# A change to a kernel

A Trainium2 kernel in Tile. Each change is traced through the code before it is run; then its result is given, and at the end why.

## The reference

~~~python
import numpy as np
import jax
import jax.numpy as jnp
def _softmax(x, axis=-1):
    return jax.nn.softmax(x, axis=axis)
def _gelu(x):
    return jax.nn.gelu(x, approximate=True)
def _silu(x):
    return jax.nn.silu(x)
def _sigmoid(x):
    return jax.nn.sigmoid(x)
def _layernorm(x, axis=-1, eps=1e-5):
    m = jnp.mean(x, axis=axis, keepdims=True)
    v = jnp.var(x, axis=axis, keepdims=True)
    return (x - m) / jnp.sqrt(v + eps)
def _scatter_add(tgt, idx, src, axis=0):
    return tgt.at[idx].add(src)
def _segment_sum(src, seg, n):
    return jax.ops.segment_sum(src, seg, n)
kernel_name = 'mk_conv_preact_d2_conv_nchw256_f8a961'
def setup_inputs(seed: int = 0):
    np.random.seed(seed)
    _w = jnp.asarray
    def _rec_inputs():
        import jax
        import jax.numpy as jnp
        _gk = jax.random.key(seed)
        x = -0.0002928 + 1 * jax.random.normal(jax.random.fold_in(_gk, 1), (4, 256, 64, 64), jnp.float32)
        return x
    x = _rec_inputs()
    def _L0_conv_setup():
        import jax, jax.numpy as jnp
        import numpy as np
        from jax import lax
        NUM_HEADS = 8
        HEAD_DIM = 32
        DIM = NUM_HEADS * HEAD_DIM
        SR = 2
        B, H, W = (4, 64, 64)
        key = jax.random.key(seed)
        ks = jax.random.split(key, 6)
        x = jax.random.normal(ks[0], (B, DIM, H, W), dtype=jnp.float32)
        Wq = jax.random.normal(ks[1], (DIM, DIM), dtype=jnp.float32) * (1.0 / np.sqrt(DIM))
        Wk = jax.random.normal(ks[2], (DIM, DIM, SR, SR), dtype=jnp.float32) * (1.0 / np.sqrt(DIM * SR * SR))
        Wv = jax.random.normal(ks[3], (DIM, DIM, SR, SR), dtype=jnp.float32) * (1.0 / np.sqrt(DIM * SR * SR))
        rel_h = jax.random.normal(ks[4], (1, NUM_HEADS, HEAD_DIM, 1, H // SR), dtype=jnp.float32)
        rel_w = jax.random.normal(ks[5], (1, NUM_HEADS, HEAD_DIM, W // SR, 1), dtype=jnp.float32)
        return {'x': x, 'Wq': Wq, 'Wk': Wk, 'Wv': Wv, 'rel_h': rel_h, 'rel_w': rel_w}
    _L0_conv_all = _L0_conv_setup()
    _L0_conv_in = {k: v for k, v in _L0_conv_all.items() if k in ('Wq', 'Wk', 'Wv', 'rel_h', 'rel_w', )}
    del _L0_conv_all
    def _L1_conv_setup():
        import jax, jax.numpy as jnp
        import numpy as np
        from jax import lax
        DIM = 256
        NUM_HEADS = 8
        AREA = 4
        HEAD_DIM = DIM // NUM_HEADS
        def _conv1x1(x, w, b):
            return jnp.einsum('bchw,oc->bohw', x, w) + b[None, :, None, None]
        def _dwconv7(x, w, b):
            y = lax.conv_general_dilated(x, w, window_strides=(1, 1), padding=[(3, 3), (3, 3)], dimension_numbers=('NCHW', 'OIHW', 'NCHW'), feature_group_count=x.shape[1])
            return y + b[None, :, None, None]
        key = jax.random.key(seed)
        ks = jax.random.split(key, 7)
        B, C, H, W = (4, DIM, 64, 64)
        x = jax.random.normal(ks[0], (B, C, H, W), dtype=jnp.float32)
        s = 0.02
        w_qkv = jax.random.normal(ks[1], (3 * C, C), dtype=jnp.float32) * s
        b_qkv = jnp.zeros((3 * C,), dtype=jnp.float32)
        w_pe = jax.random.normal(ks[2], (C, 1, 7, 7), dtype=jnp.float32) * s
        b_pe = jnp.zeros((C,), dtype=jnp.float32)
        w_proj = jax.random.normal(ks[3], (C, C), dtype=jnp.float32) * s
        b_proj = jnp.zeros((C,), dtype=jnp.float32)
        return {'x': x, 'w_qkv': w_qkv, 'b_qkv': b_qkv, 'w_pe': w_pe, 'b_pe': b_pe, 'w_proj': w_proj, 'b_proj': b_proj}
    _L1_conv_all = _L1_conv_setup()
    _L1_conv_in = {k: v for k, v in _L1_conv_all.items() if k in ('w_qkv', 'b_qkv', 'w_pe', 'b_pe', 'w_proj', 'b_proj', )}
    del _L1_conv_all
    return {
        "x": x,
        "L0_conv_Wq": _L0_conv_in["Wq"],
        "L0_conv_Wk": _L0_conv_in["Wk"],
        "L0_conv_Wv": _L0_conv_in["Wv"],
        "L0_conv_rel_h": _L0_conv_in["rel_h"],
        "L0_conv_rel_w": _L0_conv_in["rel_w"],
        "L1_conv_w_qkv": _L1_conv_in["w_qkv"],
        "L1_conv_b_qkv": _L1_conv_in["b_qkv"],
        "L1_conv_w_pe": _L1_conv_in["w_pe"],
        "L1_conv_b_pe": _L1_conv_in["b_pe"],
        "L1_conv_w_proj": _L1_conv_in["w_proj"],
        "L1_conv_b_proj": _L1_conv_in["b_proj"],
    }
def reference(x, L0_conv_Wq, L0_conv_Wk, L0_conv_Wv, L0_conv_rel_h, L0_conv_rel_w, L1_conv_w_qkv, L1_conv_b_qkv, L1_conv_w_pe, L1_conv_b_pe, L1_conv_w_proj, L1_conv_b_proj):
    import jax
    import jax.numpy as jnp
    def _L0_conv_ref(x, Wq, Wk, Wv, rel_h, rel_w):
        import jax, jax.numpy as jnp
        import numpy as np
        from jax import lax
        NUM_HEADS = 8
        HEAD_DIM = 32
        DIM = NUM_HEADS * HEAD_DIM
        SR = 2
        B, H, W = (4, 64, 64)
        b, c, h, w = x.shape
        nh, hd = (NUM_HEADS, HEAD_DIM)
        scale = hd ** (-0.5)
        dn = ('NCHW', 'OIHW', 'NCHW')
        q = jnp.einsum('oc,bchw->bohw', Wq, x).reshape(b, nh, hd, h * w)
        k = lax.conv_general_dilated(x, Wk, window_strides=(SR, SR), padding='VALID', dimension_numbers=dn).reshape(b, nh, hd, -1)
        v = lax.conv_general_dilated(x, Wv, window_strides=(SR, SR), padding='VALID', dimension_numbers=dn).reshape(b, nh, hd, -1)
        attn = jnp.einsum('bhdn,bhdm->bhnm', q, k)
        pos = (rel_h + rel_w).reshape(nh, hd, -1)
        attn = attn + jnp.einsum('bhdn,hdm->bhnm', q, pos)
        attn = jax.nn.softmax(attn * scale, axis=-1)
        out = jnp.einsum('bhdm,bhnm->bhdn', v, attn).reshape(b, c, h, w)
        return out
    def _L1_conv_ref(x, w_qkv, b_qkv, w_pe, b_pe, w_proj, b_proj):
        import jax, jax.numpy as jnp
        import numpy as np
        from jax import lax
        DIM = 256
        NUM_HEADS = 8
        AREA = 4
        HEAD_DIM = DIM // NUM_HEADS
        def _conv1x1(x, w, b):
            return jnp.einsum('bchw,oc->bohw', x, w) + b[None, :, None, None]
        def _dwconv7(x, w, b):
            y = lax.conv_general_dilated(x, w, window_strides=(1, 1), padding=[(3, 3), (3, 3)], dimension_numbers=('NCHW', 'OIHW', 'NCHW'), feature_group_count=x.shape[1])
            return y + b[None, :, None, None]
        B, C, H, W = x.shape
        N = H * W
        nh, hd, area = (NUM_HEADS, HEAD_DIM, AREA)
        Na = N // area
        Ba = B * area
        qkv = _conv1x1(x, w_qkv, b_qkv)
        qkv = qkv.reshape(B, 3 * C, N).transpose(0, 2, 1)
        qkv = qkv.reshape(Ba, Na, nh, 3, hd)
        q = qkv[:, :, :, 0, :]
        k = qkv[:, :, :, 1, :]
        v = qkv[:, :, :, 2, :]
        scale = jnp.asarray(hd, x.dtype) ** (-0.5)
        attn = jnp.einsum('bihd,bjhd->bhij', q, k) * scale
        attn = jax.nn.softmax(attn, axis=-1)
        out = jnp.einsum('bhij,bjhd->bihd', attn, v)
        out = out.reshape(B, N, C)
        v_full = v.reshape(B, N, C)
        out = out.reshape(B, H, W, C).transpose(0, 3, 1, 2)
        v_full = v_full.reshape(B, H, W, C).transpose(0, 3, 1, 2)
        out = out + _dwconv7(v_full, w_pe, b_pe)
        return _conv1x1(out, w_proj, b_proj)
    def _gn(v, G=32, eps=1e-5):
        B_, C_, H_, W_ = v.shape
        g = v.reshape(B_, G, C_ // G, H_, W_)
        m = jnp.mean(g, axis=(2, 3, 4), keepdims=True)
        s = jnp.var(g, axis=(2, 3, 4), keepdims=True)
        return ((g - m) / jnp.sqrt(s + eps)).reshape(v.shape)
    def _ln_c(v, eps=1e-6):
        m = jnp.mean(v, axis=1, keepdims=True)
        s = jnp.var(v, axis=1, keepdims=True)
        return (v - m) / jnp.sqrt(s + eps)
    def _ln_t(v, eps=1e-5):
        m = jnp.mean(v, axis=-1, keepdims=True)
        s = jnp.var(v, axis=-1, keepdims=True)
        return (v - m) / jnp.sqrt(s + eps)
    def _to_tokens(v):
        B_, C_, H_, W_ = v.shape
        return v.reshape(B_, C_, H_ * W_).transpose(0, 2, 1)
    def _from_tokens(t, like):
        B_, C_, H_, W_ = like.shape
        return t.transpose(0, 2, 1).reshape(B_, C_, H_, W_)
    x = x + _L0_conv_ref(_gn(x), L0_conv_Wq, L0_conv_Wk, L0_conv_Wv, L0_conv_rel_h, L0_conv_rel_w)
    x = x + _L1_conv_ref(_gn(x), L1_conv_w_qkv, L1_conv_b_qkv, L1_conv_w_pe, L1_conv_b_pe, L1_conv_w_proj, L1_conv_b_proj)
    return x
~~~

## The kernel

This version passes the check below. Parts that the changes do not touch are left out, as marked.

~~~python
from contextlib import ExitStack
import concourse.bass as bass
import concourse.tile as tile
from concourse import mybir
from concourse.masks import make_identity
from concourse._compat import with_exitstack
FP = mybir.dt.float32
I32 = mybir.dt.int32
AF = mybir.ActivationFunctionType
ALU = mybir.AluOpType
AX = mybir.AxisListType
P = 128
B, C, HH, WW = 4, 256, 64, 64
N = HH * WW
CT = C // P
NH, HD = 8, 32
NAREA = 4
TA = N // NAREA
RA = HH // NAREA
MK = 1024
NKT = MK // P
CH = 512
NCH = N // CH
RC = CH // WW
HALO = 3
PW = WW + 2 * HALO
RP = RA + 2 * HALO
NTAP = 49
EPS = 1e-5
SCALE = HD ** -0.5
MAX_STEPS = [[0, 1], [2, 3], [4], [5], [6], [7], [], []]
LIMIT = 1e25
BLOCKS = [("A", 0), ("A", 1), ("B", 0), ("A", 2), ("B", 1), ("A", 3), ("B", 2), ("B", 3)]
UNITS = 2 * NCH
# ... lines 35 to 46 left out
    wpe: bass.AP,
    bpe: bass.AP,
    wproj: bass.AP,
    bproj: bass.AP,
    out: bass.AP,
    bad: bass.AP,
):
    nc = tc.nc
    V, S, G, T = nc.vector, nc.scalar, nc.gpsimd, nc.tensor
    const = ctx.enter_context(tc.tile_pool(name="const", bufs=1))
    pool = ctx.enter_context(tc.tile_pool(name="work", bufs=1))
    psum = ctx.enter_context(tc.tile_pool(name="psum", bufs=1, space=bass.MemoryType.PSUM))
    dram = ctx.enter_context(tc.tile_pool(name="dram", bufs=1, space=bass.MemoryType.DRAM))
# ... lines 60 to 70 stand in the diff
        xc = chunk_tile(f"{name}_{b}_{c}")
        nc.sync.dma_start(xc, xv[b][:, :, c * CH : (c + 1) * CH])
        return xc
    first = [load_chunk(0, c, "xs") for c in range(4)]
    wq0_sb = const.tile([P, CT, C], FP, name="wq0_sb")
    wk0_sb = const.tile([P, CT, 4, C], FP, name="wk0_sb")
    wv0_sb = const.tile([P, CT, 4, C], FP, name="wv0_sb")
    wqkv_sb = const.tile([P, CT, 3, C], FP, name="wqkv_sb")
    wp_sb = const.tile([P, CT, C], FP, name="wp_sb")
    S.dma_start(wk0_sb, wk0.rearrange("(t p) k o -> p t k o", p=P))
    S.dma_start(wv0_sb, wv0.rearrange("(t p) k o -> p t k o", p=P))
    S.dma_start(wq0_sb, wq0.rearrange("(t p) o -> p t o", p=P))
    relh_sb = const.tile([P, CT, 32], FP, name="relh_sb")
    relw_sb = const.tile([P, CT, 32], FP, name="relw_sb")
    S.dma_start(relh_sb, relh.rearrange("(t p) j -> p t j", p=P))
    S.dma_start(relw_sb, relw.rearrange("(t p) j -> p t j", p=P))
    G.dma_start(wqkv_sb, wqkv.rearrange("(t p) k o -> p t k o", p=P))
    G.dma_start(wp_sb, wproj.rearrange("(t p) o -> p t o", p=P))
    wpe_sb = const.tile([P, CT, NTAP], FP, name="wpe_sb")
    G.dma_start(wpe_sb, wpe.rearrange("(t p) k -> p t k", p=P))
    bqkv_sb = const.tile([P, 3, CT], FP, name="bqkv_sb")
    G.dma_start(bqkv_sb, bqkv.rearrange("k (t p) -> p k t", p=P))
    bpe_sb = const.tile([P, CT], FP, name="bpe_sb")
    G.dma_start(bpe_sb, bpe.rearrange("(t p) -> p t", p=P))
    bproj_sb = const.tile([P, CT], FP, name="bproj_sb")
    G.dma_start(bproj_sb, bproj.rearrange("(t p) -> p t", p=P))
    bpv_sb = const.tile([P, CT], FP, name="bpv_sb")
    V.tensor_add(bpv_sb, bpe_sb, bqkv_sb[:, 2, :])
    gmat = const.tile([P, P // 8, 8], FP, name="gmat")
    G.memset(gmat, 0.125)
    G.affine_select(
        out=gmat, in_=gmat, compare_op=ALU.is_ge, fill=0.0, base=0,
        pattern=[[-8, P // 8], [0, 8]], channel_multiplier=1,
    )
    G.affine_select(
        out=gmat, in_=gmat, compare_op=ALU.is_ge, fill=0.0, base=7,
# ... lines 107 to 110 left out
    G.memset(neghalf, -0.5)
    ones = const.tile([P, P], FP, name="ones")
    G.memset(ones, 1.0)
    eps = const.tile([P, 1], FP, name="eps")
    G.memset(eps, EPS)
    sums = const.tile([P, 2, len(BLOCKS) * UNITS], FP, name="sums")
    def ps_pair(name):
        return psum.tile([P, 2, CH], FP, tag="s", name=name, bufs=3)
    plan = {}
    def at(g, j, f):
        g, j = g + int(j // NKT), int(j % NKT)
        plan.setdefault((g, j), []).append(f)
    stats, norms = {}, {}
    def stats_of(key):
        if key not in stats:
            stats[key] = pool.tile([P, CT, NCH, 6], FP, tag="st", name=f"st_{key[0]}{key[1]}", bufs=3)
        return stats[key]
    def plan_norm(key, g, j):
        name = f"{key[0]}{key[1]}"
        made = {}
        def aggregate():
            for tag, cols in (("mv", 2), ("gmean", 1), ("dev", 1), ("gvar", 1), ("rstd", 1)):
                shape = [P, CT, cols] if cols > 1 else [P, CT]
                made[tag] = pool.tile(shape, FP, tag=tag, name=f"{tag}_{name}", bufs=3)
            norms[key] = made["gmean"], made["rstd"]
            mv = made["mv"]
            for t in range(CT):
                V.bn_aggr(out=mv[:, t, :], in_=stats[key][:, t].rearrange("p c s -> p (c s)"))
        def means():
            mv, mean, dev = made["mv"], made["gmean"], made["dev"]
            ps = ps_pair(f"gm_{name}")[:, 0, :CT]
            T.matmul(ps, lhsT=gmat, rhs=mv[:, :, 0], start=True, stop=True)
            S.copy(mean, ps)
            V.tensor_sub(dev, mv[:, :, 0], mean)
            V.tensor_mul(dev, dev, dev)
            V.tensor_add(dev, dev, mv[:, :, 1])
        def variances():
            ps = ps_pair(f"gv_{name}")[:, 0, :CT]
            T.matmul(ps, lhsT=gmat, rhs=made["dev"], start=True, stop=True)
            S.activation(made["gvar"], ps, AF.Identity, bias=eps)
            G.tensor_tensor(made["rstd"], made["gvar"], neghalf, ALU.pow)
        at(g, j, aggregate)
        at(g, j + 1, means)
        at(g, j + 3, variances)
    def normalize(key, dst, src, t):
        mean, rstd = norms[key]
        V.tensor_scalar(dst, src, mean[:, t : t + 1], rstd[:, t : t + 1], ALU.subtract, ALU.mult)
    qs, ks, vs, atts = {}, {}, {}, {}
    def k_tile(key):
        ks[key] = pool.tile([P, MK], FP, tag="k", name="k_" + "_".join(map(str, key)), bufs=4)
        return ks[key]
    def v_tile(key):
        vs[key] = pool.tile([P, NKT, C], FP, tag="v", name="v_" + "_".join(map(str, key)), bufs=2)
# ... lines 164 to 170 stand in the diff
            T.matmul(
                pairs[h // 2][:, h % 2, :], lhsT=k[rows, j * P : (j + 1) * P], rhs=q[rows, :],
                start=True, stop=True,
            )
# ... lines 175 to 205 stand in the diff
            nc.sync.dma_start(recs.rearrange("h (q n) -> (h q) n", n=CH // HD), few[:, 1, :])
# ... lines 207 to 215 stand in the diff
        return atts[key]
    def plan_a(b, u, prep):
        key = ("A", b)
        areas = {}
        seen = {}
        def look(c):
            seen[c] = first[c] if b == 0 and c < len(first) else load_chunk(b, c, "xs")
        def add_stats(c):
            for t in range(CT):
# ... lines 225 to 240 stand in the diff
            ps = ps_pair(f"k0ps_{b}_{a}_{qd}")[:, 0, :256]
            for n in range(8):
                t, i, w = n // 4, n // 2 % 2, n % 2
                T.matmul(
                    ps, lhsT=wk0_sb[:, t, 2 * i + w, qd * P : (qd + 1) * P],
                    rhs=taps[a][:, t, i, w], start=(n == 0), stop=(n == 7),
                )
            S.copy(ks["A", b, qd][:, a * 256 : (a + 1) * 256], ps)
        def add_position(qd):
            k = ks["A", b, qd].rearrange("p (i j) -> p i j", j=32)
            V.tensor_add(k, k, relh_sb[:, qd : qd + 1, :].to_broadcast([P, 32, 32]))
            V.tensor_add(k, k, relw_sb[:, qd, :].unsqueeze(2).to_broadcast([P, 32, 32]))
        def make_v(a, m):
            if a == 0 and m == 0:
                v_tile(key)
            ps = ps_pair(f"v0ps_{b}_{a}_{m}")[:, 0, :C]
            for n in range(8):
                t, i, w = n // 4, n // 2 % 2, n % 2
                T.matmul(
                    ps, lhsT=taps[a][:, t, i, w, m * P : (m + 1) * P],
                    rhs=wv0_sb[:, t, 2 * i + w, :], start=(n == 0), stop=(n == 7),
                )
            S.copy(vs[key][:, 2 * a + m, :], ps)
        for c in range(NCH):
            at(prep + c // 2, 4 * (c % 2), lambda c=c: look(c))
            at(prep + c // 2, 4 * (c % 2) + 3, lambda c=c: add_stats(c))
        plan_norm(key, prep + 4, 1)
        for a in range(NAREA):
            g = u - NAREA + a
            at(g - 1, 2, lambda a=a: load(a))
            at(g - 1, 5, lambda a=a: make_taps(a))
            for qd in range(2):
                at(g, 1 + 2 * qd, lambda a=a, qd=qd: make_k(a, qd))
            for m in range(2):
                at(g, 5 + 2 * m, lambda a=a, m=m: make_v(a, m))
        for qd in range(2):
# ... lines 277 to 310 stand in the diff
                lambda n=n: qs["A", b, n // 2][:, n % 2, :],
                lambda n=n: ks["A", b, n % 2],
                lambda: vs[key],
                lambda n=n: att_of(("A", b, n // 2)),
            )
            for n in range(UNITS)
        ]
    def plan_b(b, u):
        key = ("B", b)
        hs = {}
        def load(a):
            hs[a] = pool.tile([P, CT, TA], FP, tag="h", name=f"h1_{b}_{a}", bufs=3)
            for half in range(2):
                nc.sync.dma_start(hs[a][:, :, half * CH : (half + 1) * CH], xmid[b][2 * a + half])
        def norm(a):
            for t in range(CT):
                normalize(key, hs[a][:, t, :], hs[a][:, t, :], t)
        def make_k(a, qd):
            k = k_tile(("B", b, a, qd))
            ps = ps_pair(f"k1ps_{b}_{a}_{qd}")
            for half in range(2):
                for t in range(CT):
                    T.matmul(
                        ps[:, half, :], lhsT=wqkv_sb[:, t, 1, qd * P : (qd + 1) * P],
                        rhs=hs[a][:, t, half * CH : (half + 1) * CH], start=(t == 0), stop=(t == CT - 1),
                    )
            S.activation(
                k.rearrange("p (h n) -> p h n", h=2), ps, AF.Identity, bias=bqkv_sb[:, 1, qd : qd + 1]
            )
        def make_v(a, half):
            if half == 0:
                v_tile(("B", b, a))
            ps = ps_pair(f"v1ps_{b}_{a}_{half}").rearrange("p k (m c) -> p (k m) c", m=2)
            for m in range(4):
                kt = 4 * half + m
                for t in range(CT):
                    T.matmul(
                        ps[:, m, :], lhsT=hs[a][:, t, kt * P : (kt + 1) * P],
                        rhs=wqkv_sb[:, t, 2, :], start=(t == 0), stop=(t == CT - 1),
                    )
            S.copy(vs["B", b, a][:, 4 * half : 4 * half + 4, :], ps)
        def make_q(c):
            qs["B", b, c] = pool.tile([P, 2, CH], FP, tag="q", name=f"q1_{b}_{c}", bufs=2)
            ps = ps_pair(f"q1ps_{b}_{c}")
            for qd in range(2):
                for t in range(CT):
                    T.matmul(
                        ps[:, qd, :], lhsT=wqkv_sb[:, t, 0, qd * P : (qd + 1) * P],
# ... lines 359 to 361 left out
            for qd in range(2):
                S.activation(
                    qs["B", b, c][:, qd, :], ps[:, qd, :], AF.Identity, bias=bqkv_sb[:, 0, qd : qd + 1]
                )
        for a in range(NAREA):
            g = u + 4 * a
            at(g - 6, 3, lambda a=a: load(a))
            at(g - 5, 2, lambda a=a: norm(a))
            for qd in range(2):
                at(g - 4, 1 + 4 * qd, lambda a=a, qd=qd: make_k(a, qd))
            for half in range(2):
                at(g - 2 - half, 1, lambda a=a, half=half: make_v(a, 1 - half))
        for c in range(NCH):
            at(u + 2 * c - 1, 4, lambda c=c: make_q(c))
        rest = {}
        def load_rest(c):
            cv = chunk_tile(f"cv_{b}_{c}")
            xm = chunk_tile(f"xm_{b}_{c}")
            nc.sync.dma_start(cv, conv[b][c])
            nc.sync.dma_start(xm, xmid[b][c])
            rest[c] = cv, xm
        def add_conv(c):
            G.tensor_tensor(rest[c][0], rest[c][0], atts["B", b, c], ALU.add)
        def project(c):
            cv, xm = rest[c]
            ps = ps_pair(f"ops_{b}_{c}")
            for to in range(CT):
                for t in range(CT):
                    T.matmul(
                        ps[:, to, :], lhsT=wp_sb[:, t, to * P : (to + 1) * P], rhs=cv[:, t, :],
                        start=(t == 0), stop=(t == CT - 1),
                    )
            for to in range(CT):
                S.activation(cv[:, to, :], ps[:, to, :], AF.Identity, bias=bproj_sb[:, to : to + 1])
        def finish(c):
            cv, xm = rest.pop(c)
            V.tensor_add(xm, xm, cv)
# ... lines 399 to 408 stand in the diff
                lambda n=n: qs["B", b, n // 2][:, n % 2, :],
                lambda n=n: ks["B", b, n // 4, n % 2],
                lambda n=n: vs["B", b, n // 4],
                lambda n=n: att_of(("B", b, n // 2)),
# ... lines 413 to 491 stand in the diff
        u = i * UNITS
# ... lines 493 to 508 stand in the diff
    for g, j in sorted(k for k in plan if k[0] < 0):
        do(g, j)
    engines = mybir.EngineType
# ... lines 512 to 537 stand in the diff
    V.tensor_reduce(least, within, AX.X, ALU.min)
    ps = ps_pair("count")[0:1, 0, 0:1]
    T.matmul(ps, lhsT=least, rhs=ones[:, 0:1], start=True, stop=True)
    V.tensor_scalar(bad, ps, -1.0, float(P), ALU.mult, ALU.add)
class PairUnit:
    def __init__(self, group, qd, s):
        self.group, self.qd, self.s = group, qd, s
@with_exitstack
def general_path(
    ctx: ExitStack,
    tc: tile.TileContext,
    x: bass.AP,
    wq0: bass.AP,
# ... lines 551 to 561 left out
):
    nc = tc.nc
    V, S, G, T = nc.vector, nc.scalar, nc.gpsimd, nc.tensor
    const = ctx.enter_context(tc.tile_pool(name="gconst", bufs=1))
    pool = ctx.enter_context(tc.tile_pool(name="gwork", bufs=1))
    psum = ctx.enter_context(tc.tile_pool(name="gpsum", bufs=1, space=bass.MemoryType.PSUM))
    xv = x.rearrange("b (t p) n -> b p t n", p=P)
    ov = out.rearrange("b (t p) n -> b p t n", p=P)
    def load_x(b):
        tiles = []
        for a in range(NAREA):
            xt = pool.tile([P, CT, TA], FP, tag="x", name=f"x_{a}", bufs=5)
            nc.sync.dma_start(xt, xv[bass.ds(b, 1)].rearrange("o p t n -> p (o t) n")[:, :, a * TA : (a + 1) * TA])
            tiles.append(xt)
        return tiles
    wq0_sb = const.tile([P, CT, C], FP, name="wq0_sb")
    wk0_sb = const.tile([P, CT, 4, C], FP, name="wk0_sb")
    wv0_sb = const.tile([P, CT, 4, C], FP, name="wv0_sb")
    wqkv_sb = const.tile([P, CT, 3, C], FP, name="wqkv_sb")
    wp_sb = const.tile([P, CT, C], FP, name="wp_sb")
    S.dma_start(wk0_sb, wk0.rearrange("(t p) k o -> p t k o", p=P))
    S.dma_start(wv0_sb, wv0.rearrange("(t p) k o -> p t k o", p=P))
    S.dma_start(wq0_sb, wq0.rearrange("(t p) o -> p t o", p=P))
# ... lines 585 to 590 left out
    wpe_sb = const.tile([P, CT, 49], FP, name="wpe_sb")
    G.dma_start(wpe_sb, wpe.rearrange("(t p) k -> p t k", p=P))
    bqkv_sb = const.tile([P, 3, CT], FP, name="bqkv_sb")
# ... lines 594 to 617 left out
    def ps_small(name):
        return psum.tile([P, CH], FP, tag="m", name=name, bufs=1)
    def ps_wide(name):
        return psum.tile([P, 2, CH], FP, tag="s", name=name, bufs=3)
# ... lines 622 to 651 left out
    def normed(xtiles, mean, rstd, r0, r1, name):
        h = pool.tile([P, CT, RP * WW], FP, tag="h", name=f"h_{name}", bufs=2)
        for a in range(NAREA):
            lo, hi = max(r0, a * RA), min(r1, (a + 1) * RA)
# ... lines 656 to 679 left out
    def spread_heads(tiles, cols, ps, bias):
        for i in range(4):
            dst = tiles[i % 2][64 * (i // 2) : 64 * (i // 2) + 32, cols]
            rows = slice(32 * i, 32 * i + 32)
# ... lines 684 to 689 left out
    def project_heads(tiles, cols, w, h, hcols, bias, name, wide=False):
        ps = ps_any(name, wide)
# ... lines 692 to 695 left out
        qt, half = n // 2, n % 2
# ... lines 697 to 709 left out
        V.tensor_reduce(u.nm, u.mx, AX.X, ALU.max, negate=True)
    def max_rows(u):
        ps = ps_small("nm_rows")
# ... lines 713 to 720 left out
    def probs(u, kt):
        s = ps_wide("s_exp")
        for i in range(2):
            rows = slice(64 * i, 64 * i + 33)
# ... lines 725 to 729 left out
        S.activation(p, s, AF.Exp, scale=SCALE)
        return p
    def weighted(u, av, kt, p):
        for i in range(2):
            T.matmul(
                av[64 * i : 64 * i + 64, :], lhsT=u.v[:, kt, 2 * u.qd + i, u.s : u.s + 2, :],
                rhs=p[:, i, :], start=(kt == 0), stop=(kt == NKT - 1),
            )
    def divide(u, av):
        rc = pool.tile([P, CH], FP, tag="rc", name="rc", bufs=2)
        for i in range(2):
            o = slice(64 * i + 32 * u.s, 64 * i + 32 * u.s + 32)
            d = slice(64 * i + 32 - 32 * u.s, 64 * i + 64 - 32 * u.s)
            V.reciprocal(rc[o, :], av[d, :])
            row = 32 * (u.s + 2 * i)
            V.tensor_mul(u.att[row : row + 32, u.qd, :], av[o, :], rc[o, :])
    def attend(groups, side):
        units = [PairUnit(g, g % 2, s) for g in range(len(groups)) for s in range(2)]
# ... lines 748 to 755 left out
        for ui, u in enumerate(units):
            nx = units[ui + 1] if ui + 1 < len(units) else None
            u.v, u.att = u.v_of(), u.att_of()
            av = psum.tile([P, CH], FP, tag="av", name="av", bufs=1)
            todo = side.get(ui, [])
            done = 0
            before = None
            for j in range(NKT):
# ... lines 764 to 775 left out
                before = p
# ... lines 777 to 784 left out
    def layer0(b, xs):
# ... lines 786 to 792 left out
        for a in range(NAREA):
            h = pool.tile([P, CT, RP * WW], FP, tag="h", name=f"h_0kv_{a}", bufs=2)
            taps = h[:, :, :TA].rearrange("p t (u w n) -> p t u w n", u=2, w=2)
            pixels = xs[a].rearrange("p t (i u j w) -> p t u w i j", u=2, w=2, j=32)
# ... lines 797 to 802 left out
            for qd in range(2):
# ... lines 804 to 813 left out
                for i in range(4):
                    rows = slice(32 * i, 32 * i + 32)
                    dst = ks[qd][i % 2][64 * (i // 2) : 64 * (i // 2) + 32, a * 256 : (a + 1) * 256]
# ... lines 817 to 844 left out
        def add_residual(c):
            a, half = c // 2, c % 2
            xc = xs[a][:, :, half * CH : (half + 1) * CH]
            G.tensor_tensor(xc, xc, atts[c], ALU.add)
        def finish(c):
            add_stats(st1, xs[c // 2], c // 2, c % 2)
# ... lines 851 to 868 left out
    def layer1(b, xs, st):
# ... lines 870 to 885 left out
        def make_k(a, qd, half, wide=False):
# ... lines 887 to 908 left out
        def make_pad(a, t):
            r0, r1 = rows_of(a)
            pad = pool.tile([P, RP, PW], FP, tag=f"pad{t}", name=f"pad_{a}_{t}", bufs=1)
            pads[a, t] = pad
            G.memset(pad, 0.0)
            for lo in range(r0, r1, 8):
                hi = min(lo + 8, r1)
# ... lines 916 to 923 left out
                at = lo - (a * RA - HALO)
# ... lines 925 to 929 left out
        def tap(a, n):
            dy, dx = n // 7, n % 7
            if n == 0:
                for t in range(CT):
                    accs[a, t] = pool.tile([P, TA], FP, tag=f"acc{t}", name=f"acc_{a}_{t}", bufs=1)
            src = [pads[a, t][:, dy : dy + RA, dx : dx + WW] for t in range(CT)]
            acc = [accs[a, t].rearrange("p (r w) -> p r w", w=WW) for t in range(CT)]
            w = [wpe_sb[:, t, n : n + 1] for t in range(CT)]
            if n == 0:
                V.tensor_scalar(acc[0], src[0], w[0], bpe_sb[:, 0:1], ALU.mult, ALU.add)
                S.activation(acc[1], src[1], AF.Identity, bias=bpe_sb[:, 1:2], scale=w[1])
                return
            V.scalar_tensor_tensor(acc[0], src[0], w[0], acc[0], ALU.mult, ALU.add)
            tmp = pool.tile([P, TA], FP, tag="tmp", name="tmp", bufs=2)
            S.activation(tmp.rearrange("p (r w) -> p r w", w=WW), src[1], AF.Copy, scale=w[1])
            G.tensor_tensor(accs[a, 1], accs[a, 1], tmp, ALU.add)
# ... lines 946 to 949 left out
        def finish(a, half):
            cols = slice(half * CH, (half + 1) * CH)
            for t in range(CT):
                acc = accs[a, t][:, cols]
                G.tensor_tensor(acc, acc, atts[2 * a + half][:, t, :], ALU.add)
            o = att_tile(f"o_{a}_{half}")
            for to in range(CT):
                ps = ps_small(f"ops_{a}_{half}_{to}")
                for t in range(CT):
                    T.matmul(
                        ps, lhsT=wp_sb[:, t, to * P : (to + 1) * P], rhs=accs[a, t][:, cols],
                        start=(t == 0), stop=(t == CT - 1),
                    )
                V.scalar_tensor_tensor(
                    o[:, to, :], ps, bproj_sb[:, to : to + 1], xs[a][:, to, cols], ALU.add, ALU.add
                )
            nc.sync.dma_start(
                ov[bass.ds(b, 1)].rearrange("o p t n -> p (o t) n")[:, :, a * TA + half * CH : a * TA + (half + 1) * CH], o
            )
# ... lines 969 to 997 left out
        for half in range(2):
# ... lines 999 to 1003 left out
        for half in range(2):
# ... lines 1005 to 1008 left out
def two_attention_layers(tc: tile.TileContext, *args: bass.AP):
    nc = tc.nc
    with tc.tile_pool(name="verdict", bufs=1) as pool:
# ... lines 1012 to 1021 left out
):
# ... lines 1023 to 1041 left out
    args = [
        nc.dram_tensor(f"in_{k}", v.shape, mybir.dt.from_np(v.dtype), kind="ExternalInput").ap()
        for k, v in given.items()
    ]
    args.append(nc.dram_tensor("out_0", (B, C, N), FP, kind="ExternalOutput").ap())
# ... lines 1047 to 1050 left out
~~~

## The check

Each version is built for the chip and then run in the instruction-level simulator with its race detector on. The run must end, and the outputs must be finite and agree with the reference within bounds. A version can fail by a data race, a semaphore race, a deadlock, NaN or inf, wrong values, a read of memory that it has not written, or a refusal by the build. The simulator fills memory that was never written with NaN and refuses most reads of bytes that still belong to an earlier tile. Tile gives a tile its slot at its first write; tiles of one tag take their slots in the order in which the code first writes them, while other ready work may be reordered; a deadlock over slots is found when the kernel is built.

## Change 1, to the kernel above

~~~diff
--- before.py
+++ after.py
@@ -60,11 +60,8 @@
     xv = x.rearrange("b (t p) n -> b p t n", p=P)
     ov = out.rearrange("b (t p) n -> b p t n", p=P)
     xmid = [[dram.tile([P, CT, CH], FP, name=f"xmid_{b}_{c}") for c in range(NCH)] for b in range(B)]
+    vals = [[dram.tile([P, CT, CH], FP, name=f"vals_{b}_{c}") for c in range(NCH)] for b in range(B)]
     conv = [[dram.tile([P, CT, CH], FP, name=f"conv_{b}_{c}") for c in range(NCH)] for b in range(B)]
-    def load_area(b, a):
-        xa = pool.tile([P, CT, TA], FP, tag="xa", name=f"xa_{b}_{a}", bufs=1)
-        nc.sync.dma_start(xa, xv[b][:, :, a * TA : (a + 1) * TA])
-        return xa
     def chunk_tile(name):
         return pool.tile([P, CT, CH], FP, tag="chunk", name=name, bufs=7)
     def load_chunk(b, c, name):
@@ -164,7 +161,7 @@
         return vs[key]
     def scores(unit, j):
         q, k = unit[1](), unit[2]()
-        p = [pool.tile([P, 2, CH], FP, tag="p", name="p", bufs=5) for _ in range(2)]
+        p = [pool.tile([P, 2, CH], FP, tag="p", name="p", bufs=10) for _ in range(2)]
         pairs = [ps_pair("s"), ps_pair("s")]
         for h in range(4):
             rows = slice(HD * h, HD * h + HD)
@@ -175,31 +172,34 @@
         for i in range(2):
             S.activation(p[i], pairs[i], AF.Exp, scale=SCALE)
         return p
-    def weighted(unit, j, p, sums_ps):
-        av, den = sums_ps
+    def weighted(unit, j, p, av):
         v = unit[3]()
         for h in range(4):
             T.matmul(
                 av[HD * h : HD * h + HD, :], lhsT=v[:, j, unit[0] * P + HD * h : unit[0] * P + HD * h + HD],
                 rhs=p[h // 2][:, h % 2, :], start=(j == 0), stop=(j == NKT - 1),
             )
+    def add_up(p, q):
+        G.dma_start(p[0], q[0], accum_op=ALU.add)
+        V.tensor_add(p[1], p[1], q[1])
+    dens, avs = {}, {}
+    def divisors(g, n, p):
+        if n == 0:
+            dens[g] = psum.tile([P, CH], FP, tag="den", name="den", bufs=1)
         for h in range(4):
             T.matmul(
-                den[HD * h : HD * h + HD, :], lhsT=ones[:, :HD],
-                rhs=p[h // 2][:, h % 2, :], start=(j == 0), stop=(j == NKT - 1),
-            )
-    def divide(g, unit, sums_ps):
-        av, den = sums_ps
-        av_sb = pool.tile([P, CH], FP, tag="av", name="av_sb", bufs=2)
+                dens[g][HD * h : HD * h + HD, :], lhsT=ones[:, :HD],
+                rhs=p[h // 2][:, h % 2, :], start=(n == 0), stop=(n == NKT // 2 - 1),
+            )
+    def divide(g, unit):
         den_sb = pool.tile([P, CH], FP, tag="den", name="den_sb", bufs=1)
-        rb = pool.tile([P, CH], FP, tag="rb", name="rb", bufs=2)
+        rb = pool.tile([P, CH], FP, tag="rb", name="rb", bufs=1)
         few = pool.tile([P, 2, CH // HD], FP, tag="few", name="few", bufs=2)
-        dens = dram.tile([4, CH], FP, tag="dens", name=f"dens_{g}", bufs=4)
+        rows = dram.tile([4, CH], FP, tag="rows", name=f"rows_{g}", bufs=4)
         recs = dram.tile([4, CH], FP, tag="recs", name=f"recs_{g}", bufs=4)
-        S.copy(den_sb, den)
-        S.copy(av_sb, av)
-        nc.sync.dma_start(dens, den_sb[0:P:HD, :])
-        nc.sync.dma_start(few[:, 0, :], dens.rearrange("h (q n) -> (h q) n", n=CH // HD))
+        S.copy(den_sb, dens.pop(g))
+        nc.sync.dma_start(rows, den_sb[0:P:HD, :])
+        nc.sync.dma_start(few[:, 0, :], rows.rearrange("h (q n) -> (h q) n", n=CH // HD))
         def reciprocals():
             V.reciprocal(few[:, 1, :], few[:, 0, :])
             V.tensor_reduce(sums[:, :, g], few, AX.X, ALU.add)
@@ -207,9 +207,9 @@
             for h in range(4):
                 nc.sync.dma_start(rb[HD * h : HD * h + HD, :], recs[h : h + 1, :].to_broadcast([HD, CH]))
         def multiply():
-            V.tensor_mul(unit[4]()[:, unit[0], :], av_sb, rb)
-        at(g + 1, 3, reciprocals)
-        at(g + 1, 6, multiply)
+            V.tensor_mul(unit[4]()[:, unit[0], :], avs.pop(g), rb)
+        at(g + 1, 6, reciprocals)
+        at(g + 2, 1, multiply)
     def att_of(key):
         if key not in atts:
             atts[key] = pool.tile([P, CT, CH], FP, tag="att", name="att_" + "_".join(map(str, key)), bufs=2)
@@ -225,16 +225,19 @@
                 V.bn_stats(out=stats_of(key)[:, t, c, :], in_=seen[c][:, t, :])
         taps = {}
         def load(a):
-            areas[a] = load_area(b, a)
+            areas[a] = [load_chunk(b, 2 * a + half, "xa") for half in range(2)]
         def make_taps(a):
             h = pool.tile([P, CT, TA], FP, tag="h", name=f"taps_{b}_{a}", bufs=3)
             taps[a] = h.rearrange("p t (u w n) -> p t u w n", u=2, w=2)
-            pixels = areas[a].rearrange("p t (i u j w) -> p t u w i j", u=2, w=2, j=32)
-            for t in range(CT):
-                for i in range(2):
-                    normalize(
-                        key, taps[a][:, t, i].rearrange("p w (i j) -> p w i j", j=32), pixels[:, t, i], t
-                    )
+            for half, part in enumerate(areas.pop(a)):
+                pixels = part.rearrange("p t (i u j w) -> p t u w i j", u=2, w=2, j=32)
+                for t in range(CT):
+                    for i in range(2):
+                        normalize(
+                            key,
+                            taps[a][:, t, i, :, P * half : P * half + P].rearrange("p w (i j) -> p w i j", j=32),
+                            pixels[:, t, i], t,
+                        )
         def make_k(a, qd):
             if a == 0:
                 k_tile(("A", b, qd))
@@ -277,34 +280,38 @@
             at(u - 1, 5 + qd, lambda qd=qd: add_position(qd))
         xcs, hqs = {}, {}
         def fetch(c):
-            xcs[c] = load_chunk(b, c, "xc")
+            hqs[c] = load_chunk(b, c, "hq")
         def norm_chunk(c):
-            hqs[c] = chunk_tile(f"hq_{b}_{c}")
-            for t in range(CT):
-                normalize(key, hqs[c][:, t, :], xcs[c][:, t, :], t)
+            for t in range(CT):
+                normalize(key, hqs[c][:, t, :], hqs[c][:, t, :], t)
         def make_q(c):
+            hq = hqs.pop(c)
             qs["A", b, c] = pool.tile([P, 2, CH], FP, tag="q", name=f"q0_{b}_{c}", bufs=2)
             ps = ps_pair(f"q0ps_{b}_{c}")
             for qd in range(2):
                 for t in range(CT):
                     T.matmul(
-                        ps[:, qd, :], lhsT=wq0_sb[:, t, qd * P : (qd + 1) * P], rhs=hqs[c][:, t, :],
+                        ps[:, qd, :], lhsT=wq0_sb[:, t, qd * P : (qd + 1) * P], rhs=hq[:, t, :],
                         start=(t == 0), stop=(t == CT - 1),
                     )
             S.copy(qs["A", b, c], ps)
+        def load_residual(c):
+            xcs[c] = load_chunk(b, c, "xc")
         def add_residual(c):
             G.tensor_tensor(xcs[c], xcs[c], atts["A", b, c], ALU.add)
         def store_chunk(c):
-            for t in range(CT):
-                V.bn_stats(out=stats_of(("B", b))[:, t, c, :], in_=xcs[c][:, t, :])
-            nc.sync.dma_start(xmid[b][c], xcs[c])
+            xc = xcs.pop(c)
+            for t in range(CT):
+                V.bn_stats(out=stats_of(("B", b))[:, t, c, :], in_=xc[:, t, :])
+            nc.sync.dma_start(xmid[b][c], xc)
         for c in range(NCH):
             g = u + 2 * c
             at(g - 2, 4, lambda c=c: fetch(c))
             at(g - 1, 1, lambda c=c: norm_chunk(c))
             at(g - 1, 4, lambda c=c: make_q(c))
-            at(g + 2, 7, lambda c=c: add_residual(c))
-            at(g + 3, 2, lambda c=c: store_chunk(c))
+            at(g + 2, 2, lambda c=c: load_residual(c))
+            at(g + 3, 2, lambda c=c: add_residual(c))
+            at(g + 3, 4, lambda c=c: store_chunk(c))
         return [
             (
                 n % 2,
@@ -399,10 +406,10 @@
             nc.sync.dma_start(ov[b][:, :, c * CH : (c + 1) * CH], xm)
         for c in range(NCH):
             g = u + 2 * c
-            at(g + 2, 1, lambda c=c: load_rest(c))
-            at(g + 2, 7, lambda c=c: add_conv(c))
-            at(g + 3, 2, lambda c=c: project(c))
-            at(g + 3, 4, lambda c=c: finish(c))
+            at(g + 2, 3, lambda c=c: load_rest(c))
+            at(g + 3, 2, lambda c=c: add_conv(c))
+            at(g + 3, 5, lambda c=c: project(c))
+            at(g + 3, 7, lambda c=c: finish(c))
         return [
             (
                 n % 2,
@@ -413,79 +420,68 @@
             )
             for n in range(UNITS)
         ]
-    halos = {}
-    def plan_conv(b, a, start, pace):
-        key = ("B", b)
-        r0 = 0 if a == 0 else a * RA + HALO
-        r1 = min(HH, (a + 1) * RA + HALO)
-        top = a * RA - HALO
-        hc = []
+    def plan_values(b, c, start):
+        made = {}
         def load():
-            hc.append(pool.tile([P, CT, (RA + HALO) * WW], FP, tag="hc", name=f"hc_{b}_{a}", bufs=1))
-            for c in range(r0 // RC, (r1 - 1) // RC + 1):
-                lo, hi = max(r0, c * RC), min(r1, (c + 1) * RC)
+            made["h"] = chunk_tile(f"hv_{b}_{c}")
+            nc.sync.dma_start(made["h"], xmid[b][c])
+        def norm():
+            for t in range(CT):
+                normalize(("B", b), made["h"][:, t, :], made["h"][:, t, :], t)
+        def values():
+            h = made.pop("h")
+            ps = ps_pair(f"vals_ps_{b}_{c}")
+            for t in range(CT):
+                for tt in range(CT):
+                    T.matmul(
+                        ps[:, t, :], lhsT=wqkv_sb[:, tt, 2, t * P : (t + 1) * P], rhs=h[:, tt, :],
+                        start=(tt == 0), stop=(tt == CT - 1),
+                    )
+            for t in range(CT):
+                S.activation(h[:, t, :], ps[:, t, :], AF.Identity, bias=bqkv_sb[:, 2, t : t + 1])
+            nc.sync.dma_start(vals[b][c], h)
+        when = int(start * NKT)
+        at(0, when, load)
+        at(0, when + 5, norm)
+        at(0, when + 7, values)
+    def plan_conv(b, a, t, start, pace):
+        made = {}
+        top, bottom = max(0, a * RA - HALO), min(HH, (a + 1) * RA + HALO)
+        def load():
+            made["v"] = pool.tile([P, RP, WW], FP, tag="vin", name=f"vin_{b}_{a}_{t}", bufs=2)
+            for c in range(top // RC, (bottom - 1) // RC + 1):
+                lo, hi = max(top, c * RC), min(bottom, (c + 1) * RC)
                 nc.sync.dma_start(
-                    hc[0][:, :, (lo - r0) * WW : (hi - r0) * WW],
-                    xmid[b][c][:, :, (lo - c * RC) * WW : (hi - c * RC) * WW],
+                    made["v"][:, lo - top : hi - top, :],
+                    vals[b][c][:, t, (lo - c * RC) * WW : (hi - c * RC) * WW].rearrange("p (r w) -> p r w", w=WW),
                 )
-        def norm():
-            for t in range(CT):
-                part = hc[0][:, t, : (r1 - r0) * WW]
-                normalize(key, part, part, t)
-        def plan_tile(t, start):
-            made = {}
-            def clear():
-                made["pad"] = pool.tile([P, RP, PW], FP, tag="pad", name=f"pad_{b}_{a}_{t}", bufs=2)
-                G.memset(made["pad"], 0.0)
-                if a > 0:
-                    G.tensor_copy(made["pad"][:, : 2 * HALO, HALO : HALO + WW], halos[t])
-            def fill(lo, hi, last):
-                ps = ps_pair(f"pad_ps_{b}_{a}_{t}_{lo}")
-                n = 0
-                for at_ in range(lo, hi, RC):
-                    rows = min(RC, hi - at_)
-                    for tt in range(CT):
-                        T.matmul(
-                            ps[:, n, : rows * WW], lhsT=wqkv_sb[:, tt, 2, t * P : (t + 1) * P],
-                            rhs=hc[0][:, tt, (at_ - r0) * WW : (at_ - r0 + rows) * WW],
-                            start=(tt == 0), stop=(tt == CT - 1),
-                        )
-                    n += 1
-                S.activation(
-                    made["pad"][:, lo - top : hi - top, HALO : HALO + WW],
-                    ps.rearrange("p k (r w) -> p (k r) w", w=WW)[:, : hi - lo, :],
-                    AF.Identity, bias=bqkv_sb[:, 2, t : t + 1],
+        def tap(dy, dx):
+            y0, y1 = max(0, -dy - a * RA), min(RA, HH - dy - a * RA)
+            x0, x1 = max(0, -dx), min(WW, WW - dx)
+            up = a * RA + dy - top
+            src = made["v"][:, y0 + up : y1 + up, x0 + dx : x1 + dx]
+            n = (dy + HALO) * 7 + dx + HALO
+            w = wpe_sb[:, t, n : n + 1]
+            if dy == 0 and dx == 0:
+                made["acc"] = pool.tile([P, RA, WW], FP, tag="acc", name=f"acc_{b}_{a}_{t}", bufs=2)
+                V.tensor_scalar(made["acc"], src, w, bpv_sb[:, t : t + 1], ALU.mult, ALU.add)
+            else:
+                dst = made["acc"][:, y0:y1, x0:x1]
+                V.scalar_tensor_tensor(dst, src, w, dst, ALU.mult, ALU.add)
+        def store():
+            for half in range(2):
+                nc.sync.dma_start(
+                    conv[b][2 * a + half][:, t, :],
+                    made["acc"][:, half * RC : (half + 1) * RC, :].rearrange("p r w -> p (r w)"),
                 )
-                if last and a < NAREA - 1:
-                    halos[t] = pool.tile([P, 2 * HALO, WW], FP, tag=f"halo{t}", name=f"halo_{b}_{a}_{t}", bufs=1)
-                    G.tensor_copy(halos[t], made["pad"][:, RA:, HALO : HALO + WW])
-            def tap(n):
-                dy, dx = n // 7, n % 7
-                src = made["pad"][:, dy : dy + RA, dx : dx + WW]
-                w = wpe_sb[:, t, n : n + 1]
-                if n == 0:
-                    made["acc"] = pool.tile([P, TA], FP, tag="acc", name=f"acc_{b}_{a}_{t}", bufs=2)
-                    made["rows"] = made["acc"].rearrange("p (r w) -> p r w", w=WW)
-                    V.tensor_scalar(made["rows"], src, w, bpv_sb[:, t : t + 1], ALU.mult, ALU.add)
-                else:
-                    V.scalar_tensor_tensor(made["rows"], src, w, made["rows"], ALU.mult, ALU.add)
-            def store():
-                for half in range(2):
-                    nc.sync.dma_start(
-                        conv[b][2 * a + half][:, t, :], made["acc"][:, half * CH : (half + 1) * CH]
-                    )
-            when = lambda units: ((start + units) * NKT) // 1
-            at(0, when(-1.0), clear)
-            parts = [(lo, min(lo + 2 * RC, r1)) for lo in range(r0, r1, 2 * RC)]
-            for n, (lo, hi) in enumerate(parts):
-                at(0, when(-0.7 + 0.3 * n), lambda lo=lo, hi=hi: fill(lo, hi, hi == r1))
-            for n in range(NTAP):
-                at(0, when(pace * n / NTAP), lambda n=n: tap(n))
-            at(0, when(pace), store)
-        at(0, ((start - 1.6) * NKT) // 1, load)
-        at(0, ((start - 1.2) * NKT) // 1, norm)
-        for t in range(CT):
-            plan_tile(t, start + t * pace)
+        when = lambda units: int((start + units) * NKT)
+        at(0, when(-0.9), load)
+        taps = [(0, 0)] + [
+            (dy, dx) for dy in range(-HALO, HALO + 1) for dx in range(-HALO, HALO + 1) if dy or dx
+        ]
+        for n, (dy, dx) in enumerate(taps):
+            at(0, when(pace * n / NTAP), lambda dy=dy, dx=dx: tap(dy, dx))
+        at(0, when(pace), store)
     units = []
     ends = {}
     for i, (layer, b) in enumerate(BLOCKS):
@@ -493,16 +489,19 @@
         if layer == "A":
             units += plan_a(b, u, u - UNITS)
             ends[b] = u + UNITS
-            plan_norm(("B", b), u + UNITS + 1, 3)
+            plan_norm(("B", b), u + UNITS + 1, 5)
         else:
             units += plan_b(b, u)
     pace = 3.3
     start = 0.0
     for b in range(B):
-        start = max(start, ends[b] + 3.4)
+        start = max(start, ends[b] + 4.5)
+        for c in range(NCH):
+            plan_values(b, c, start - 2.4 + max(0, c - 2) * pace)
         for a in range(NAREA):
-            plan_conv(b, a, start, pace)
-            start += CT * pace
+            for t in range(CT):
+                plan_conv(b, a, t, start, pace)
+                start += pace
     def do(g, j):
         for f in plan.pop((g, j), []):
             f()
@@ -512,26 +511,32 @@
     ctx.enter_context(
         tc.manual_schedule(engines={engines.PE, engines.Activation, engines.DVE, engines.Pool, engines.SP})
     )
-    before = None
-    for g, unit in enumerate(units):
-        for j in range(NKT):
-            p = scores(unit, j)
-            if j > 0:
-                do(g, j)
-            if before is not None:
-                weighted(*before)
-                if j == 0:
-                    divide(g - 1, units[g - 1], before[3])
-                    do(g, j)
-            elif j == 0:
-                do(g, j)
+    before, later = None, {}
+    last = len(units) * NKT
+    step = 0
+    while step < last or plan or later:
+        g, j = divmod(step, NKT)
+        if step < last:
+            p = scores(units[g], j)
+        do(g, j)
+        if before is not None:
+            weighted(*before)
             if j == 0:
-                both = [psum.tile([P, CH], FP, tag=name, name=name, bufs=1) for name in ("av", "den")]
-            before = (unit, j, p, both)
-    weighted(*before)
-    divide(len(units) - 1, units[-1], before[3])
-    while plan:
-        do(*min(plan))
+                avs[g - 1] = pool.tile([P, CH], FP, tag="av", name="av_sb", bufs=2)
+                S.copy(avs[g - 1], before[3])
+        if step < last:
+            if j == 0:
+                av = psum.tile([P, CH], FP, tag="av", name="av", bufs=1)
+            if j % 2:
+                add_up(before[2], p)
+                later[step + 3] = g, j // 2, before[2]
+        before = (units[g], j, p, av) if step < last else None
+        if step in later:
+            g, n, p = later.pop(step)
+            divisors(g, n, p)
+            if n == NKT // 2 - 1:
+                divide(g, units[g])
+        step += 1
     within = pool.tile([P, 2 * len(units)], FP, tag="within", name="within", bufs=1)
     V.tensor_scalar(within, sums.rearrange("p k g -> p (k g)"), LIMIT, None, ALU.is_le)
     least = pool.tile([P, 1], FP, tag="least", name="least", bufs=1)
~~~

### Trace

1. Hunks in order.
- New DRAM tiles `vals`; `load_area` and tag "xa" go.
- Tag "p": bufs 5 to 10.
- `weighted` keeps only `av`. New `add_up` (accumulating DMA on G, add on V) and `divisors` (PSUM tag "den"). `divide` loses `av_sb`, "rb" gets bufs 1, `dens` becomes `rows`.
- `reciprocals` moves to (g+1,6), `multiply` to (g+2,1) and reads `avs`.
- Areas load as two "chunk" tiles; `make_taps` works per half.
- `hq` is normalised in place; the residual is loaded separately; stores come later.
- Layer B tail moves later.
- `plan_values` writes `vals`; `plan_conv` drops "pad", "halo" and "hc", adds "vin", clips the taps.
- Norm B at j=5; conv start is ends+4.5.
- The main loop is flattened into `step`.

2. `add_up` and `divisors`. At odd j, `weighted(*before)` reads p of j-1, then `add_up(before[2], p)` overwrites it with p(j-1)+p(j). Tile draws that write-after-read edge from the tile access history. `later[step + 3]` gives n=0..3 at steps 8g+4, 8g+6, 8g+8, 8g+10, so `start=(n == 0)`, `stop=(n == 3)` cover all 8 key tiles. Each head writes `dens[g][HD * h : HD * h + HD, :]`, its own quadrant; the Trainium skill, "PSUM — Partial Sum Buffer", says groups in different quadrants of one bank are independent. `G.dma_start(..., accum_op=ALU.add)` is issued from GpSimd on SBUF tiles; the Trainium skill, "DMA: Bandwidth & Descriptors", allows accumulation only from that queue and warns about other accesses to the same bytes. The readers of p[0] are matmuls that Tile orders around the DMA.

3. Slots. An even-j pair of p lives from step s to s+4, an odd-j pair from s to s+1. When `scores` writes at even step s+4, pairs s, s+2, s+3, s+4 are live: 8 tiles. Even in strict rotation the pair of s+5 would take the slots of s, released at s+4. Ten is enough. PSUM: "s" 3×2 banks, "av" 1, "den" 1, total 8. `dens[g]` is copied out at 8g+10, `dens[g+1]` first written at 8g+12. `av` is copied at j=0, and its successor is first written at j=1.

4. `divide(g)` runs at (g+1,2), `reciprocals` at (g+1,6), `multiply` at (g+2,1). `rb` of g+1 is first written at (g+2,6), after `multiply` of g, so one slot suffices. `avs[g]` lives (g+1,0) to (g+2,1); `avs[g+2]` is written at (g+3,0): two slots. Chunk c has units g, g+1, multiplied at (g+2,1) and (g+3,1); `add_residual` and `add_conv` at (g+3,2) follow both. Last unit 127: step 1024 has j=0 with `before` set, so `avs[127]` is copied; `divisors` n=3 comes at 1026.

5. Taps. A half is 512 pixels, 8 image rows: i=4, u=2, j=32, w=2. The destination `P * half : P * half + P` is 128 = 4×32 per w, at output rows 4·half onward. The layout equals the old one.

6. Timing of values. E=ends[b]. The last `store_chunk` is at (E+1,4); `plan_norm` gives aggregate (E+1,5), variances (E+2,0). For b=0, E=16, start=20.5: c=0..2 have `when`=int(18.1×8)=144, load (18,0), norm (18,5), values (18,7). Conv a=0,t=0 loads at int(19.6×8)=156, needing rows 0..18, chunks 0..2: written at 151. Area 1 loads at 26.2, needs chunks 1..4; chunk 4 is at 24.7+0.9=25.6. Area 2 loads at 32.8, chunk 6 done 32.2; area 3 at 39.4, chunk 7 done 35.5. The offsets are relative, so every b behaves alike.

7. Conv against `load_rest`. Starts: 20.5, 46.9, 73.3, 100.5 (ends 16, 32, 64, 96). B blocks begin at u=32, 64, 96, 112. Area a is stored at start+6.6(a+1) and first read at (u+4a+2,3). b=0: 27.1/34.4, 33.7/38.4, 40.3/42.4, 46.9/46.4. The last pair needs steps: chunk 6 has g=32+12=44, `load_rest` at (46,3), step 371. The store of a=3,t=1 has start 20.5+7×3.3=43.6, `when(pace)`=int(46.9×8)=375. The read is emitted four steps before that write.

8. Does the passing code have the same gap? Old start 16+3.4=19.4, last store 45.8×8=366, read at (46,1)=369: write first. The change moved the store by 1.1 units (9 steps) and the read by only 2 steps. Check of the constants: BLOCKS[2] is ("B",0), `u = i * UNITS`=32, UNITS=16; `ends[0]`=16. The eight increments of 3.3 give 26.4. So `nc.sync.dma_start(cv, conv[b][c])` for b=0, c=6 reads all of `conv[0][6]`, while only `[:, 0, :]` was stored (a=3,t=0, at 43.6×8=348). Half t=1 is written at step 375, later in program order; Tile orders that store after the read. The read takes unwritten DRAM. Chunk 7 is read at (48,3)=387, after the store.

9. The NaN path. `cv[:, 1, :]` holds the fill; `add_conv` at (47,2), `project` at (47,5) contracts over both t, `finish` stores `out` for batch 0, chunk 6. `bad` is formed from `sums` only, the sums of the softmax denominators and of their reciprocals, which stay finite. The lines that branch to `general_path` are left out; nothing printed raises `bad` here. Other batches: b=1 last store 73.3 against 78.4; b=2 99.7 against 110.4; b=3 start 100.5, areas 107.1/114.4, 113.7/118.4, 120.3/122.4, 126.9/126.4: the same miss, step 1015 against 1011.

10. "chunk" slots, 7. Around (18,0): `first` is gone; block A1 holds hq (g-2,4 to g-1,4) and xc (g+2,2 to g+3,4); three `hv` tiles live 18.0–18.7; stats loads for later A blocks start at prep. With u=16: hq for g=20 from (18,4), xc for g=16 from (18,2), xc of A0's last chunk freed (17,4). Prep of A2 is 32. That is 5. Near 44–48: cv, xm, two `xa` tiles for a short span, hq, three `hv` of b=1 at 44.4–45.3 (steps 355–362). B0 chunk 5 (g=42): cv, xm from (44,3) to (45,7). `xa` for A2 (u=48): a=1 loads (44,2), taps (44,5); a=2 (45,2) to (45,5). At step 356=(44,4): 2+2+3=7, exactly full. At (45,2)=362: 2+3+2=7. hq loads at (46,4). It fits without slack.

11. Values. The old `fill` wrote v with `bqkv_sb[:, 2]` inside a zeroed pad; `vals` holds the same, and clipped taps equal zero padding. Tap a=0, dy=-3: y0=3, up=-3, source rows 0..12. Tap a=3, dy=3: top=45, y1=13, up=6, rows 6..18 of the 19 loaded. Centre tap first writes all of `acc`. SBUF: "p" +20 KiB, "chunk" unchanged; removed xa 8, hc 9.5, rb 2, halos 3, pads 12 against vin 11 KiB: a net fall.

12. Weighing. The slots and operands close, with "chunk" exactly full as a residual build risk. The certain fault is the DMA from `conv[0][6]` at step 371 before its t=1 half is stored. The source is a DRAM tile, partly written, with no earlier owner, so the copy should carry the NaN fill into `cv` and onward; a refusal as an unwritten read is the near alternative. The forecast is NaN.

Verdict before the run: it produces NaN or inf (chance of passing: 3 in 100).

### Result

The version produced NaN or inf.

~~~text
NonfiniteError: conv_0_6_140 has 65536 nan elements, 50%
~~~

## Trying a fix

Steps 7 to 9 found this: `conv_0_6` is `conv[0][6]`, and the 65536 NaN elements, 50% of 2·128·512, are its t=1 half, read at step 371 and stored at 375. Batch 3 repeats it, 1011 against 1015. The read has to move behind the store.

~~~diff
--- before.py
+++ after.py
@@ -407,5 +407,5 @@
         for c in range(NCH):
             g = u + 2 * c
-            at(g + 2, 3, lambda c=c: load_rest(c))
+            at(g + 3, 0, lambda c=c: load_rest(c))
             at(g + 3, 2, lambda c=c: add_conv(c))
             at(g + 3, 5, lambda c=c: project(c))
~~~

The tight reads move to steps 376 and 1016, after the stores at 375 and 1015, so each load waits for a written tile; the margin is one step. `add_conv` at (g+3,2) still follows the load. The lives of `cv` and `xm` only become shorter, so "chunk" should need no more than seven slots. What remains is a later fault, in the last batches, that the NaN hid. Chance of passing: 88 in 100.

The patched version passed the check.

The run confirms that reads at 376 and 1016 come late enough, and it shows no later fault; the patched version was not run on a chip. The patch cures the fault, since each load of `conv` is now planned after both stores. It gives up five steps of lead between `load_rest` and `add_conv`, which leaves two, and keeps the rest of the change. The margin stays one step, so the constants remain fragile.

## Why change 1 failed

Tile takes dependencies from program order, so it makes a store that is planned later wait for the read instead of the read for the store. The original kernel was protected by its constant `ends[b] + 3.4`: last store 366, read 369.

The code settles that a chip is harmed too: `cv[:, 1, :]` would hold stale DRAM bytes, which `project` mixes into every output channel of that chunk.

The trace in hindsight. Steps 7 and 8 decided it: their store and read steps recount, as do 366/369 for the original kernel and 1015/1011 in step 9.

Step 10 holds: three `hv`, hq and xc give 5 near unit 18, and cv, xm, two `xa` and three `hv` give 7 at (44,4) and at (45,2).

Step 9 rested on left-out branch lines; the check stopped at the DRAM tile, before `out`. The result settles the slot doubt, since the build succeeded, and NaN over a refused read. The patched version passed with the same slot counts and a later load.

To carry over. When a change shifts start offsets, pace or the place of a load in a hand-planned schedule that passes data through DRAM tiles, compute the step of the last store and the first load for every consumer chunk, the last area of each batch above all. A load planned before its store is ordered that way by Tile and reads unwritten bytes, or older ones where the tile was written before.
